# A change to a kernel

A Trainium2 kernel in Tile for eight cores. Each change is traced through the code before it is run; then its result is given, and at the end why.

## The inputs

From the reference program:

~~~python
kernel_name = 'mk_adaln_ffn_d2_seqx_r8_ce3ab3'
~~~

The reference program's inputs, by name, type and shape, before any split over the cores:

~~~text
x: bfloat16 [4, 256, 256]
fside_BxSx1_0: bfloat16 [4, 256, 1]
cond_2048: bfloat16 [4, 256]
L0_ffn_w_gate: bfloat16 [1024, 256]
L0_ffn_w_up: bfloat16 [1024, 256]
L0_ffn_w_down: bfloat16 [256, 1024]
L1_cond_W_ih: bfloat16 [256, 768]
L1_cond_W_hh: bfloat16 [256, 768]
L1_cond_b_ih: bfloat16 [768]
L1_cond_b_hh: bfloat16 [768]
L1_ffn_w_gate: bfloat16 [1024, 256]
L1_ffn_w_up: bfloat16 [1024, 256]
L1_ffn_w_down: bfloat16 [256, 1024]
L1_ffn_ln_weight: bfloat16 [1024]
~~~

## The kernel

This version passes the check below.

~~~python
import numpy as np
import ml_dtypes
import concourse.bass as bass
import concourse.tile as tile
from concourse import mybir
from concourse.dve_ops import TENSOR_MUL_SAT
F32 = mybir.dt.float32
BF = mybir.dt.bfloat16
I32 = mybir.dt.int32
I16 = mybir.dt.int16
ENG = (mybir.EngineType.DVE, mybir.EngineType.Activation, mybir.EngineType.PE, mybir.EngineType.Pool, mybir.EngineType.SP)
A = mybir.AluOpType
ACT = mybir.ActivationFunctionType
AX = mybir.AxisListType
RG = [list(range(8))]
ROWS8 = ("core_a", "core_b", "hbm")
TOPK = 2560
NIT = 6
TOL = 0.0625
WIN = 0.007
BIG = 3.0e38
MAGIC23 = 1.5 * 2.0**23
def input_shard_spec():
    b = ("core_a", "core_b")
    return {
        "x": (b, None, None),
        "fside_BxSx1_0": (b, None, None),
        "cond_2048": (b, None),
        "L0_ffn_w_gate": (ROWS8, None),
        "L0_ffn_w_up": (ROWS8, None),
        "L0_ffn_w_down": (None, ROWS8),
        "L1_ffn_w_gate": (ROWS8, None),
        "L1_ffn_w_up": (ROWS8, None),
        "L1_ffn_w_down": (None, ROWS8),
    }
def kernel(tc, ins, outs):
    nc = tc.nc
    V, S, G, T = nc.vector, nc.scalar, nc.gpsimd, nc.tensor
    out = outs[0]
    eye = np.eye(128)
    one = np.ones((128, 128))
    tab_d = nc.inline_tensor(np.concatenate([eye, 1 - eye, one, one, 1 - eye], 1).astype(ml_dtypes.bfloat16), name="mask_tab")
    tri_d = nc.inline_tensor(np.triu(np.ones((128, 128)), 1).astype(ml_dtypes.bfloat16), name="tri_tab")
    frac_d = nc.inline_tensor((np.arange(1, 33) / 33.0).astype(np.float32).reshape(1, 32), name="frac_tab")
    with tc.sbuf_pool(name="sb", bufs=1) as sb, tc.psum_pool(name="ps", bufs=1) as ps, tc.manual_schedule(engines=set(ENG)), nc.allow_low_precision(reason="integer counts up to 256 and a first guess of the threshold"):
        def psum(tag, shape, dt=F32):
            return ps.tile(shape, dt, name=tag, tag=tag)
        def warm(tag, n, w=512):
            p = psum(tag, [128, 512])
            for _ in range(n):
                T.matmul(p[:, 0:w], tab[:, 0:128], tab[:, 128:128 + w], start=True, stop=True)
        ones_b = sb.tile([128, 128], BF, name="ones_b")
        V.memset(ones_b[:], 1.0)
        xb = sb.tile([128, 2, 256], BF, name="xb")
        nc.sync.dma_start(out=xb[:], in_=ins["x"][0, :, :].rearrange("(a p) d -> p a d", a=2))
        w0 = sb.tile([128, 768], BF, name="w0")
        nc.scalar.dma_start(out=w0[:, 0:256], in_=ins["L0_ffn_w_gate"][:, :])
        junk = sb.tile([128, 512], F32, name="junk")
        S.activation(junk[:, 0:8], ones_b[:, 0:8], ACT.Exp)
        condb = sb.tile([128, 256], BF, name="condb")
        nc.sync.dma_start(out=condb[:], in_=ins["cond_2048"][0:1, :].broadcast_to([128, 256]))
        nc.sync.dma_start(out=w0[:, 256:512], in_=ins["L0_ffn_w_up"][:, :])
        tab = sb.tile([128, 640], BF, name="tab")
        nc.sync.dma_start(out=tab[:], in_=tab_d[:, :])
        ident = tab[:, 0:128]
        fsb = sb.tile([128, 2], BF, name="fsb")
        nc.sync.dma_start(out=fsb[:], in_=ins["fside_BxSx1_0"][0, :, 0].rearrange("(a p) -> p a", a=2))
        nc.sync.dma_start(out=w0[:, 512:768].rearrange("p (c i) -> p c i", c=2), in_=ins["L0_ffn_w_down"][:, :].rearrange("(c p) i -> p c i", c=2))
        frac = sb.tile([128, 32], F32, name="frac")
        nc.sync.dma_start(out=frac[:], in_=frac_d[0:1, :].broadcast_to([128, 32]))
        w1 = sb.tile([128, 768], BF, name="w1")
        nc.sync.dma_start(out=w1[:, 0:256], in_=ins["L1_ffn_w_gate"][:, :])
        nc.sync.dma_start(out=w1[:, 256:512], in_=ins["L1_ffn_w_up"][:, :])
        nc.sync.dma_start(out=w1[:, 512:768].rearrange("p (c i) -> p c i", c=2), in_=ins["L1_ffn_w_down"][:, :].rearrange("(c p) i -> p c i", c=2))
        condT = sb.tile([128, 2], BF, name="condT")
        nc.sync.dma_start(out=condT[:], in_=ins["cond_2048"][0, :].rearrange("(c p) -> p c", c=2))
        wih = sb.tile([128, 2, 768], BF, name="wih")
        nc.sync.dma_start(out=wih[:], in_=ins["L1_cond_W_ih"][:, :].rearrange("(c p) g -> p c g", c=2))
        whh = sb.tile([128, 2, 768], BF, name="whh")
        nc.sync.dma_start(out=whh[:], in_=ins["L1_cond_W_hh"][:, :].rearrange("(c p) g -> p c g", c=2))
        bia = sb.tile([2, 768], BF, name="bia")
        nc.sync.dma_start(out=bia[0:1, :], in_=ins["L1_cond_b_ih"][:].rearrange("(o g) -> o g", o=1))
        nc.sync.dma_start(out=bia[1:2, :], in_=ins["L1_cond_b_hh"][:].rearrange("(o g) -> o g", o=1))
        bhn = sb.tile([1, 256], BF, name="bhn")
        nc.sync.dma_start(out=bhn[:], in_=ins["L1_cond_b_hh"][512:768].rearrange("(o g) -> o g", o=1))
        lnw = sb.tile([128, 1024], BF, name="lnw")
        nc.sync.dma_start(out=lnw[:], in_=ins["L1_ffn_ln_weight"][:].rearrange("(o g) -> o g", o=1).broadcast_to([128, 1024]))
        pidv = nc.vector.partition_id()
        hv = pidv % 2
        idxv = hv * pidv
        pidg = nc.gpsimd.partition_id()
        idxg = (pidg % 2) * pidg
        ones_f = sb.tile([128, 128], F32, name="ones_f")
        V.memset(ones_f[:], 1.0)
        half_b = sb.tile([128, 128], BF, name="half_b")
        V.memset(half_b[:], 0.5)
        magic = sb.tile([128, 1], F32, name="magic")
        V.memset(magic[:], MAGIC23)
        ones_r = sb.tile([2, 128], BF, name="ones_r")
        V.memset(ones_r[:], 1.0)
        mh = sb.tile([128, 1], F32, name="mh")
        V.memset(mh[:], -0.5)
        every0 = sb.tile([128, 8, 512], BF, name="every0")
        every0d = sb.tile([128, 8, 256], BF, name="every0d")
        every1 = sb.tile([128, 8, 768], BF, name="every1")
        allok = sb.tile([128, 8, 1], F32, name="allok")
        allst = sb.tile([128, 8, 3], F32, name="allst")
        bnds = [sb.tile([128, 9, 2], BF, name=f"bnd{k}") for k in range(NIT)]
        outall = sb.tile([128, 8, 256], BF, name="outall")
        with tc.collective(
            replica_groups=RG,
            shared_outs=[every0[:], every0d[:], every1[:], allst[:], allok[:], outall[:]] + [b[:] for b in bnds[1:]],
            sems=8 + NIT,
        ) as cc:
            nsem = [0]
            def bcast(dst, src):
                sem = cc.sems[nsem[0]]
                nsem[0] += 1
                inc = cc.remote_dma_broadcast_einops(dst, src, remote_sem=sem, repeat="R p f -> S p R f")
                cc.wait_inc(sem, inc, acquire=[dst])
            nmx = sb.tile([128, 2], F32, name="nmx")
            fs = sb.tile([128, 2], F32, name="fs")
            ex = sb.tile([128, 2, 256], F32, name="ex")
            ssum = sb.tile([128, 2], F32, name="ssum")
            rs = sb.tile([128, 2], F32, name="rs")
            rf = sb.tile([128, 2], F32, name="rf")
            adj = sb.tile([128, 2, 256], F32, name="adj")
            pos = sb.tile([128, 2], BF, name="pos")
            for i in range(2):
                V.tensor_reduce(nmx[:, i:i + 1], xb[:, i, :], AX.X, A.max, negate=True)
                S.activation(ex[:, i, :], xb[:, i, :], ACT.Exp, bias=nmx[:, i:i + 1], accum_out=ssum[:, i:i + 1])
            am = sb.tile([128, 24], BF, name="am")
            ew = sb.tile([128, 24], BF, name="ew")
            iw = sb.tile([128, 24], BF, name="iw")
            bw = sb.tile([128, 24], BF, name="bw")
            yw = sb.tile([128, 768], BF, name="yw")
            mw = sb.tile([128, 768], BF, name="mw")
            tw = sb.tile([128, 768], BF, name="tw")
            qw = sb.tile([128, 768], BF, name="qw")
            GU, DN = (0, 16), (16, 24)
            def blk(t, r):
                return t[:, 32 * r[0]:32 * r[1]].rearrange("p (b e) -> p b e", e=32)
            def flat(t, r):
                return t[:, 32 * r[0]:32 * r[1]]
            def sca(t, r):
                return t[:, r[0]:r[1]].unsqueeze(2).broadcast_to([128, r[1] - r[0], 32])
            def wq_max(r):
                V.tensor_reduce(am[:, r[0]:r[1]], blk(w0, r), AX.X, A.max, apply_absolute_value=True)
            def wq_scale(r):
                e = ew[:, r[0]:r[1]]
                V.tensor_scalar(e, e, 2.0**-100, None, A.max)
                V.tensor_scalar(iw[:, r[0]:r[1]].bitcast(I16), e.bitcast(I16), -1.0, float(256 << 7), A.mult, A.add)
                V.tensor_scalar(bw[:, r[0]:r[1]], e, 0.25, None, A.mult)
            def wq_mul(r):
                V.custom_op(TENSOR_MUL_SAT, out=blk(yw, r), in0=blk(w0, r), in1=sca(iw, r), s0=6.0, s1=-6.0)
            def wq_exp(r):
                V.tensor_scalar(flat(mw, r).bitcast(I16), flat(yw, r).bitcast(I16), 0x7F80, None, A.bitwise_and)
                V.tensor_scalar(flat(mw, r), flat(mw, r), 1.0, 96.0, A.max, A.mult)
            def wq_add(r):
                V.tensor_tensor(flat(tw, r), flat(yw, r), flat(mw, r), A.add)
            def wq_sub(r):
                V.tensor_tensor(flat(tw, r), flat(tw, r), flat(mw, r), A.subtract)
            def wq_fin(r):
                V.tensor_tensor(blk(qw, r), blk(tw, r), sca(bw, r), A.mult)
            def wtrans(q, dst, tagp, n0, n1):
                n = n1 - n0
                p = psum(tagp, [128, 128 * n], BF)
                for i in range(n):
                    T.transpose(p[:, 128 * i:128 * i + 128], q[:, 128 * (n0 + i):128 * (n0 + i) + 128], ident)
                S.activation(dst[:], p[:], ACT.Copy)
            wq_max(GU)
            V.tensor_scalar(fs[:], fsb[:], 1.0 / 16.0, None, A.mult)
            V.reciprocal(rs[:], ssum[:])
            condm = sb.tile([128, 2, 256], BF, name="condm")
            V.tensor_tensor(condm[:], condb[:].unsqueeze(1).broadcast_to([128, 2, 256]), tab[:, 128:640].rearrange("p (a d) -> p a d", a=2), A.mult)
            V.tensor_tensor(rf[:], rs[:], fs[:], A.mult)
            V.tensor_scalar(ew[:, 0:16].bitcast(I16), am[:, 0:16].bitcast(I16), 0x7F80, None, A.bitwise_and)
            for i in range(2):
                V.scalar_tensor_tensor(adj[:, i, :], ex[:, i, :], rf[:, i:i + 1], condm[:, i, :], A.mult, A.mult)
                S.activation(junk[:, 256 * i:256 * i + 256], adj[:, i, :], ACT.Relu, accum_out=pos[:, i:i + 1])
            wq_scale(GU)
            adjf = adj[:].rearrange("p a b -> p (a b)")
            wq_mul(GU)
            pm = psum("pB", [128, 8])
            for i in range(2):
                T.matmul(pm[:, 0:1], ones_b[:], pos[:, i:i + 1], start=(i == 0), stop=(i == 1))
            t0 = sb.tile([128, 2], F32, name="t0")
            V.tensor_scalar(t0[:, 0:1], pm[:, 0:1], 5.90 / 65536.0, None, A.mult)
            V.tensor_scalar(t0[:, 1:2], pm[:, 0:1], -5.90 / 65536.0, None, A.mult)
            cnt = sb.tile([128, 2], BF, name="cnt")
            cj = sb.tile([128, 512], BF, name="cj")
            V.tensor_scalar(cj[:, 0:256], adj[:, 0, :], t0[:, 0:1], 0.0, A.is_ge, A.add, accum_out=cnt[:, 0:1])
            S.activation(junk[:, 0:256], adj[:, 1, :], ACT.Sign, bias=t0[:, 1:2], accum_out=cnt[:, 1:2])
            pc = psum("pD", [128, 8])
            T.matmul(pc[:, 0:1], ones_b[:], cnt[:, 0:1], start=True, stop=False)
            T.matmul(pc[:, 0:1], half_b[:], cnt[:, 1:2], start=False, stop=True)
            wq_exp(GU)
            slope = 1.0 / (1.32 * TOPK)
            t1 = sb.tile([128, 4], F32, name="t1")
            V.tensor_scalar(t1[:, 0:1], pc[:, 0:1], slope, 1.0 + (16384.0 - TOPK) * slope, A.mult, A.add)
            V.tensor_scalar(t1[:, 1:2], t1[:, 0:1], t0[:, 0:1], 1.0 + WIN, A.mult, A.mult)
            V.tensor_scalar(t1[:, 2:3], t1[:, 0:1], t0[:, 1:2], 1.0 + WIN, A.mult, A.mult)
            V.tensor_scalar(t1[:, 3:4], t1[:, 0:1], t0[:, 0:1], 1.0 - WIN, A.mult, A.mult)
            hi, nhi, lo = t1[:, 1:2], t1[:, 2:3], t1[:, 3:4]
            hc = sb.tile([128, 2], BF, name="hc")
            for i in range(2):
                S.activation(junk[:, 0:256], adj[:, i, :], ACT.Sign, bias=nhi, accum_out=hc[:, i:i + 1])
            S.activation(junk[:, 0:8], ones_b[:, 0:8], ACT.Silu)
            wst = sb.tile([128, 1], F32, name="wst")
            offs = sb.tile([128, 3, 32], F32, name="offs")
            pw = sb.tile([128, 3], F32, name="pw")
            nw = sb.tile([128, 3], F32, name="nw")
            G.tensor_tensor(wst[:], hi, lo, A.subtract)
            for r in range(3):
                G.tensor_scalar(offs[:, r, :], frac[:], wst[:], 33.0 ** -r, A.mult, A.mult)
                G.tensor_scalar(nw[:, r:r + 1], wst[:], -(33.0 ** -(r + 1)), None, A.mult)
                G.tensor_scalar(pw[:, r:r + 1], wst[:], 33.0 ** -(r + 1), None, A.mult)
            mskd = sb.tile([128, 512], F32, name="mskd")
            V.scalar_tensor_tensor(mskd[:], adjf, hi, adjf, A.is_lt, A.mult)
            wq_add(GU)
            cand = sb.tile([128, 8], F32, name="cand")
            V.max(cand[:], mskd[:])
            wq_sub(GU)
            ph_ = psum("pB", [128, 8])
            for i in range(2):
                T.matmul(ph_[:, 0:1], half_b[:], hc[:, i:i + 1], start=(i == 0), stop=(i == 1))
            mine0 = sb.tile([128, 512], BF, name="mine0")
            kk = sb.tile([128, 1], F32, name="kk")
            cnd = [sb.tile([128, 8], F32, name=f"cnd{r}") for r in range(3)]
            V.tensor_scalar(cnd[0][:], cand[:], lo, None, A.subtract)
            wq_fin(GU)
            pw0 = psum("pA", [128, 512], BF)
            for i in range(4):
                T.transpose(pw0[:, 128 * i:128 * i + 128], qw[:, 128 * i:128 * i + 128], ident)
            S.activation(mine0[:], pw0[:], ACT.Copy)
            V.tensor_scalar(kk[:], ph_[:, 0:1], -1.0, TOPK - 32768.0, A.mult, A.add)
            cmpt = sb.tile([128, 8, 32], BF, name="cmpt")
            jj = sb.tile([128, 3], F32, name="jj")
            j32 = sb.tile([128, 32], F32, name="j32")
            lox = sb.tile([128, 3], F32, name="lox")
            fill = [
                [lambda: wq_max(DN)],
                [lambda: V.tensor_scalar(ew[:, 16:24].bitcast(I16), am[:, 16:24].bitcast(I16), 0x7F80, None, A.bitwise_and), lambda: wq_scale(DN)],
                [lambda: wq_mul(DN)],
            ]
            for r in range(3):
                V.tensor_tensor(cmpt[:], cnd[r][:].unsqueeze(2).broadcast_to([128, 8, 32]), offs[:, r, :].unsqueeze(1).broadcast_to([128, 8, 32]), A.is_ge)
                p32 = psum("pD", [128, 32])
                for i in range(8):
                    T.matmul(p32[:], ones_b[:], cmpt[:, i, :], start=(i == 0), stop=(i == 7))
                warm("pH", 8, 128)
                for f in fill[r]:
                    f()
                V.tensor_scalar(j32[:], p32[:], kk[:], 0.0, A.is_ge, A.add, accum_out=jj[:, r:r + 1])
                if r < 2:
                    V.scalar_tensor_tensor(cnd[r + 1][:], jj[:, r:r + 1].broadcast_to([128, 8]), nw[:, r:r + 1], cnd[r][:], A.mult, A.add)
                V.scalar_tensor_tensor(lox[:, r:r + 1], jj[:, r:r + 1], pw[:, r:r + 1], lo if r == 0 else lox[:, r - 1:r], A.mult, A.add)
            thr = lox[:, 2:3]
            nthr = sb.tile([128, 1], F32, name="nthr")
            G.tensor_scalar(nthr[:], thr, -1.0, None, A.mult)
            bcast(every0[:], mine0[:])
            st = sb.tile([128, 3], F32, name="st")
            for i in range(3):
                S.activation(junk[:, 0:256], w1[:, 256 * i:256 * i + 256], ACT.Abs, accum_out=st[:, i:i + 1])
            bcast(allst[:], st[:])
            mask = sb.tile([128, 256], BF, name="mask")
            V.tensor_scalar(mask[:], adj[:, bass.ds(hv, 1), :].rearrange("p o d -> p (o d)"), thr, None, A.is_ge)
            pmt = psum("pB", [128, 2, 128], BF)
            for k in range(2):
                T.transpose(pmt[:, k, :], mask[:, 128 * k:128 * k + 128], ident)
            maskT = sb.tile([128, 2, 128], BF, name="maskT")
            V.tensor_copy(maskT[:], pmt[:])
            wq_exp(DN)
            wq_add(DN)
            wq_sub(DN)
            wq_fin(DN)
            stt = sb.tile([128, 3], F32, name="stt")
            V.tensor_reduce(stt[:], allst[:].rearrange("p r f -> p f r"), AX.X, A.add)
            pgs = [psum("pE", [128, 512]), psum("pF", [128, 512])]
            pus = [psum("pG", [128, 512]), psum("pH", [128, 512])]
            mine0d = sb.tile([128, 256], BF, name="mine0d")
            sg = sb.tile([128, 1024], F32, name="sg")
            xo = sb.tile([128, 256], BF, name="xo")
            G.tensor_copy(xo[:], xb[:, bass.ds(pidg % 2, 1), :].rearrange("p o d -> p (o d)"))
            pxt = psum("pD", [128, 2, 128], BF)
            for n in range(2):
                for k in range(2):
                    T.matmul(pgs[n][:], maskT[:, k, :], every0[:, 4 * n:4 * n + 4, 128 * k:128 * k + 128], start=(k == 0), stop=(k == 1))
                for k in range(2):
                    T.matmul(pus[n][:], maskT[:, k, :], every0[:, 4 * n:4 * n + 4, 256 + 128 * k:384 + 128 * k], start=(k == 0), stop=(k == 1))
                S.activation(sg[:, 512 * n:512 * n + 512], pgs[n][:], ACT.Silu)
                if n == 0:
                    pst = psum("pB", [128, 8])
                    T.matmul(pst[:, 0:3], ones_f[:], stt[:], start=True, stop=True)
            wtrans(qw, mine0d, "pC", 4, 6)
            bcast(every0d[:], mine0d[:])
            for k in range(2):
                T.transpose(pxt[:, k, :], xo[:, 128 * k:128 * k + 128], ident)
            xT = sb.tile([128, 2, 128], F32, name="xT")
            S.activation(xT[:], pxt[:], ACT.Copy)
            wsc = sb.tile([128, 3], F32, name="wsc")
            thp = sb.tile([128, 3], F32, name="thp")
            thn = sb.tile([128, 3], F32, name="thn")
            tern = sb.tile([128, 768], BF, name="tern")
            tpos = sb.tile([128, 768], BF, name="tpos")
            tneg = sb.tile([128, 768], BF, name="tneg")
            mine1 = sb.tile([128, 768], BF, name="mine1")
            hf = sb.tile([128, 2], BF, name="hf")
            okc = sb.tile([128, 1], F32, name="okc")
            def l1_scales():
                V.tensor_scalar(wsc[:], pst[:, 0:3], 1.0 / 262144.0, 1e-5, A.mult, A.max)
                V.tensor_scalar(thp[:], wsc[:], 0.5 * (1 + 2.0**-23), None, A.mult)
                V.tensor_scalar(thn[:], wsc[:], -0.5 * (1 + 2.0**-23), None, A.mult)
            def l1_tern():
                for i in range(3):
                    sl = slice(256 * i, 256 * i + 256)
                    S.activation(tpos[:, sl], w1[:, sl], ACT.Sign, bias=thp[:, i:i + 1])
                    S.activation(tneg[:, sl], w1[:, sl], ACT.Sign, bias=thn[:, i:i + 1])
                for i in range(2):
                    S.activation(junk[:, 0:256], adj[:, i, :], ACT.Sign, bias=nthr[:], accum_out=hf[:, i:i + 1])
                S.activation(junk[:, 0:8], ones_b[:, 0:8], ACT.Sigmoid)
            def l1_sum(i):
                sl = slice(256 * i, 256 * i + 256)
                G.tensor_tensor(tern[:, sl], tpos[:, sl], tneg[:, sl], A.add)
            iqT = sb.tile([128, 8, 128], BF, name="iqT")
            inter = [sb.tile([128, 512], F32, name=f"inter{n}") for n in range(2)]
            ab = [sb.tile([128, 16], F32, name=f"ab{n}") for n in range(2)]
            iv = [sb.tile([128, 16], F32, name=f"iv{n}") for n in range(2)]
            eb = [sb.tile([128, 16], F32, name=f"eb{n}") for n in range(2)]
            yq = [sb.tile([128, 512], F32, name=f"yq{n}") for n in range(2)]
            mq = [sb.tile([128, 512], BF, name=f"mq{n}") for n in range(2)]
            qq = [sb.tile([128, 512], BF, name=f"qq{n}") for n in range(2)]
            iq = [sb.tile([128, 512], BF, name=f"iq{n}") for n in range(2)]
            def b3(t, lo=0, hi=16):
                return t[:, 32 * lo:32 * hi].rearrange("p (b e) -> p b e", e=32)
            def bb(t, lo=0, hi=16):
                return t[:, lo:hi].unsqueeze(2).broadcast_to([128, hi - lo, 32])
            def f_inter(n):
                V.tensor_tensor(inter[n][:], sg[:, 512 * n:512 * n + 512], pus[n][:], A.mult)
            def f_max(n):
                V.tensor_reduce(ab[n][:], b3(inter[n]), AX.X, A.max, apply_absolute_value=True)
            def f_scale(n):
                V.tensor_scalar(ab[n][:], ab[n][:], 2.0**-100, None, A.max)
                V.tensor_scalar(iv[n][:].bitcast(I32), ab[n][:].bitcast(I32), 0x7F800000, 0x7F800000, A.bitwise_and, A.bitwise_xor)
                V.tensor_scalar(eb[n][:].bitcast(I32), ab[n][:].bitcast(I32), 0x7F800000, None, A.bitwise_and)
            def f_mul(n):
                V.custom_op(TENSOR_MUL_SAT, out=b3(yq[n]), in0=b3(inter[n]), in1=bb(iv[n]), s0=3.75, s1=-3.75)
            def f_exp(n):
                hi16 = yq[n][:].bitcast(I16).rearrange("p (f t) -> p f t", t=2)[:, :, 1]
                V.tensor_scalar(mq[n][:].bitcast(I16), hi16, 0x7F80, None, A.bitwise_and)
                V.tensor_scalar(mq[n][:], mq[n][:], 0.5, 1.5 * 2.0**20, A.max, A.mult)
            def f_round_a(E, n, lo, hi):
                c = slice(32 * lo, 32 * hi)
                E.tensor_tensor(yq[n][:, c], yq[n][:, c], mq[n][:, c], A.add)
            def f_round_b(E, n, lo, hi):
                c = slice(32 * lo, 32 * hi)
                E.tensor_tensor(qq[n][:, c], yq[n][:, c], mq[n][:, c], A.subtract)
                E.tensor_tensor(b3(iq[n], lo, hi), b3(qq[n], lo, hi), bb(eb[n], lo, hi), A.mult)
            def f_round(E, n, lo, hi):
                f_round_a(E, n, lo, hi)
                f_round_b(E, n, lo, hi)
            ptq = psum("pA", [128, 8, 128], BF)
            def f_trans(n, h):
                for j in range(2 * h, 2 * h + 2):
                    T.transpose(ptq[:, 4 * n + j, :], iq[n][:, 128 * j:128 * j + 128], ident)
                S.activation(iqT[:, 4 * n + 2 * h:4 * n + 2 * h + 2, :], ptq[:, 4 * n + 2 * h:4 * n + 2 * h + 2, :], ACT.Copy)
            inn = sb.tile([128, 2, 128], BF, name="inn")
            gib = sb.tile([128, 4, 128], BF, name="gib")
            hs = [sb.tile([128, 2, 129], BF, name=f"hs{i}") for i in range(2)]
            r_ = sb.tile([128, 2, 128], BF, name="r_")
            z_ = sb.tile([128, 2, 128], F32, name="z_")
            o_ = sb.tile([128, 2, 128], BF, name="o_")
            u_ = sb.tile([128, 2, 128], BF, name="u_")
            v_ = sb.tile([128, 2, 128], BF, name="v_")
            n_ = sb.tile([128, 2, 128], BF, name="n_")
            b_ = sb.tile([128, 2, 128], BF, name="b_")
            def gates(i):
                return [psum(("pC", "pA")[i], [128, 2, 128]), psum(("pE", "pF")[i], [128, 2, 128]), psum(("pG", "pH")[i], [128, 2, 128])]
            pi = psum("pB", [128, 2, 128])
            nxt = gates(0)
            def gru_bias():
                for c in range(2):
                    T.matmul(nxt[2][:, c, :], bhn[:, 128 * c:128 * c + 128], ones_r[0:1, :], start=(c == 0), stop=(c == 1))
                for c in range(2):
                    T.matmul(nxt[0][:, c, :], bia[:, 128 * c:128 * c + 128], ones_r[:, :], start=(c == 0), stop=False)
                for c in range(2):
                    T.matmul(pi[:, c, :], bia[0:1, 512 + 128 * c:640 + 128 * c], ones_r[0:1, :], start=(c == 0), stop=False)
                for c in range(2):
                    T.matmul(nxt[1][:, c, :], bia[:, 256 + 128 * c:384 + 128 * c], ones_r[:, :], start=(c == 0), stop=False)
            f_inter(0)
            f_max(0)
            f_inter(1)
            f_scale(0)
            f_mul(0)
            l1_scales()
            l1_tern()
            f_max(1)
            f_exp(0)
            f_round(G, 0, 9, 16)
            f_scale(1)
            f_mul(1)
            f_round_a(V, 0, 0, 9)
            f_exp(1)
            f_round_b(V, 0, 0, 9)
            warm("pF", 8)
            f_trans(0, 0)
            for i in range(3):
                l1_sum(i)
            f_round(G, 1, 13, 16)
            f_round(V, 1, 0, 7)
            f_trans(0, 1)
            f_round(V, 1, 7, 13)
            warm("pF", 4)
            f_trans(1, 0)
            wtrans(tern, mine1, "pC", 0, 6)
            pcf = psum("pH", [128, 8])
            for i in range(2):
                T.matmul(pcf[:, 0:1], ones_b[:], hf[:, i:i + 1], start=(i == 0), stop=(i == 1))
            bcast(every1[:], mine1[:])
            gru_bias()
            f_trans(1, 1)
            x1T = sb.tile([128, 2, 128], BF, name="x1T")
            pys = psum("pD", [128, 2, 128])
            for ks in ((0, 1, 2, 3, 4, 5), (6, 7)):
                for c in range(2):
                    for k in ks:
                        T.matmul(pys[:, c, :], every0d[:, k, 128 * c:128 * c + 128], iqT[:, k, :], start=(k == 0 and c == 0), stop=(k == 7 and c == 1))
            for c in range(2):
                V.scalar_tensor_tensor(x1T[:, c, :], pys[:, c, :], 0.5, xT[:, c, :], A.mult, A.add)
            def hmm(pp, c, g, k, rhs):
                gs = slice(128 * (g + c), 128 * (g + c) + 128)
                T.matmul(pp[:, c, :], whh[:, k, gs], rhs[:, k, 0:128], start=False, stop=(k == 1 and c == 1))
            for pp, g in ((nxt[0], 0), (pi, 4), (nxt[1], 2)):
                for k in range(2):
                    for c in range(2):
                        T.matmul(pp[:, c, :], wih[:, k, 128 * (g + c):128 * (g + c) + 128], x1T[:, k, :], start=False, stop=(k == 1 and c == 1))
            for k in range(NIT):
                G.tensor_copy(bnds[k][:, 0, :], condT[:])
            G.memset(bnds[0][:, 1:9, :], 0.0)
            for it in range(NIT):
                prev, cur = hs[(it + 1) % 2], hs[it % 2]
                pr, pz, pn = nxt
                bs = bnds[it]
                if it > 0:
                    for pp, c, g, k in (
                        (pr, 0, 0, 0), (pr, 1, 0, 0), (pn, 0, 4, 0), (pn, 1, 4, 0), (pz, 0, 2, 0), (pz, 1, 2, 0),
                        (pr, 0, 0, 1), (pr, 1, 0, 1), (pn, 0, 4, 1), (pn, 1, 4, 1), (pz, 0, 2, 1), (pz, 1, 2, 1),
                    ):
                        hmm(pp, c, g, k, prev)
                    bcast(bs[:, 1:9, :], prev[:, :, 128])
                G.tensor_copy(cur[:, :, 0], bs[:, bass.ds(idxg, 1), :].rearrange("p o c -> p (o c)"))
                for c in range(2):
                    S.activation(r_[:, c, :], pr[:, c, :], ACT.Sigmoid)
                for c in range(2):
                    V.tensor_tensor(u_[:, c, :], r_[:, c, :], pn[:, c, :], A.mult)
                if it == 0:
                    for c in range(2):
                        V.tensor_tensor(v_[:, c, :], u_[:, c, :], pi[:, c, :], A.add)
                    vv = v_
                else:
                    vv = pv
                    for c in range(2):
                        T.matmul(pv[:, c, :], ident, u_[:, c, :], start=False, stop=(c == 1))
                for c in range(2):
                    S.activation(o_[:, c, :], pz[:, c, :], ACT.Sigmoid, scale=-1.0)
                S.activation(z_[:, 0, :], pz[:, 0, :], ACT.Sigmoid)
                S.activation(n_[:, 0, :], vv[:, 0, :], ACT.Tanh)
                S.activation(n_[:, 1, :], vv[:, 1, :], ACT.Tanh)
                S.activation(z_[:, 1, :], pz[:, 1, :], ACT.Sigmoid)
                if it == 0:
                    V.tensor_copy(gib[:, 0:2, :], pr[:])
                for c in range(2):
                    V.tensor_tensor(b_[:, c, :], o_[:, c, :], n_[:, c, :], A.mult)
                for c in range(2):
                    V.tensor_tensor_scan(cur[:, c, 1:129], z_[:, c, :], b_[:, c, :], bs[:, bass.ds(idxv, 1), c], A.mult, A.add)
                if it == 0:
                    V.tensor_copy(gib[:, 2:4, :], pz[:])
                    V.tensor_copy(inn[:], pi[:])
                    pyr = psum("pD", [128, 256])
                    for k in range(8):
                        T.matmul(pyr[:], iqT[:, k, :], every0d[:, k, :], start=(k == 0), stop=(k == 7))
                if it + 1 < NIT:
                    nxt = gates((it + 1) % 2)
                    T.matmul(nxt[0][:], ident, gib[:, 0:2, :], start=True, stop=False)
                    for c in range(2):
                        T.matmul(nxt[2][:, c, :], bhn[:, 128 * c:128 * c + 128], ones_r[0:1, :], start=(c == 0), stop=False)
                    T.matmul(nxt[1][:], ident, gib[:, 2:4, :], start=True, stop=False)
                    pv = psum("pB", [128, 2, 128])
                    T.matmul(pv[:], ident, inn[:], start=True, stop=False)
                if it == 0:
                    x1r = sb.tile([128, 256], F32, name="x1r")
                    V.scalar_tensor_tensor(x1r[:], pyr[:], 0.5, xo[:], A.mult, A.add)
                    V.tensor_scalar(okc[:], pcf[:, 0:1], 2.0 * TOPK - 65536.0, None, A.is_equal)
                    V.scalar_tensor_tensor(okc[:], thr, 0.0, okc[:], A.is_gt, A.mult)
                else:
                    warm("pD", 2)
            hfin = hs[(NIT - 1) % 2]
            S.activation(junk[:, 0:8], ones_b[:, 0:8], ACT.Silu)
            def rowmajor():
                pt = psum("pA", [128, 2, 128], BF)
                for c in range(2):
                    T.transpose(pt[:, c, :], hfin[:, c, 1:129], ident)
                return pt
            ph = rowmajor()
            phf = ph[:].rearrange("p a b -> p (a b)")
            ha = sb.tile([128, 4], F32, name="ha")
            V.tensor_reduce(ha[:, 0:1], phf, AX.X, A.max, apply_absolute_value=True)
            V.tensor_scalar(ha[:, 0:1], ha[:, 0:1], 1e-5, None, A.max)
            V.reciprocal(ha[:, 1:2], ha[:, 0:1])
            V.tensor_scalar(ha[:, 1:2], ha[:, 1:2], 127.0, None, A.mult)
            sgu = sb.tile([128, 3], F32, name="sgu")
            V.tensor_scalar(sgu[:], wsc[:], ha[:, 0:1], 0.5 / 127.0, A.mult, A.mult)
            qr = sb.tile([128, 256], F32, name="qr")
            V.tensor_scalar(qr[:], phf, ha[:, 1:2], MAGIC23, A.mult, A.add)
            qb = sb.tile([128, 256], BF, name="qb")
            V.tensor_scalar(qb[:], qr[:], MAGIC23, None, A.subtract)
            warm("pD", 7)
            pq = psum("pC", [128, 2, 128], BF)
            for c in range(2):
                T.transpose(pq[:, c, :], qb[:, 128 * c:128 * c + 128], ident)
            qT = sb.tile([128, 2, 128], BF, name="qT")
            V.tensor_copy(qT[:], pq[:])
            dif = sb.tile([128, 2, 128], F32, name="dif")
            okv = sb.tile([128, 2], F32, name="okv")
            V.tensor_tensor(dif[:], hs[0][:, :, 1:129], hs[1][:, :, 1:129], A.subtract)
            V.tensor_reduce(okv[:, 0:1], dif[:].rearrange("p a b -> p (a b)"), AX.X, A.max, apply_absolute_value=True)
            V.scalar_tensor_tensor(okv[:, 1:2], okv[:, 0:1], TOL, okc[:], A.is_le, A.mult)
            bcast(allok[:], okv[:, 1:2])
            hh = sb.tile([128, 1024], F32, name="hh")
            hw = sb.tile([128, 1024], F32, name="hw")
            ss = sb.tile([128, 2], F32, name="ss")
            hm = sb.tile([128, 2], F32, name="hm")
            for n in range(2):
                pg = psum("pE" if n == 0 else "pF", [128, 512])
                pu = psum("pG" if n == 0 else "pH", [128, 512])
                for k in range(2):
                    T.matmul(pg[:], qT[:, k, :], every1[:, 4 * n:4 * n + 4, 128 * k:128 * k + 128], start=(k == 0), stop=(k == 1))
                for k in range(2):
                    T.matmul(pu[:], qT[:, k, :], every1[:, 4 * n:4 * n + 4, 256 + 128 * k:384 + 128 * k], start=(k == 0), stop=(k == 1))
                sl = slice(512 * n, 512 * n + 512)
                S.activation(sg[:, sl], pg[:], ACT.Silu, scale=sgu[:, 0:1])
                V.scalar_tensor_tensor(hh[:, sl], pu[:], sgu[:, 1:2], sg[:, sl], A.mult, A.mult)
                S.activation(junk[:], hh[:, sl], ACT.Square, scale=1.0 / 32.0, accum_out=ss[:, n:n + 1])
                a, m, e = 512 * n, 512 * n + 256, 512 * n + 512
                G.tensor_tensor(hw[:, m:e], hh[:, m:e], lnw[:, m:e], A.mult)
                if n == 1:
                    V.tensor_reduce(hm[:, 0:1], hw[:, 0:512], AX.X, A.max, apply_absolute_value=True)
                V.tensor_tensor(hw[:, a:m], hh[:, a:m], lnw[:, a:m], A.mult)
                if n == 1:
                    V.tensor_reduce(hm[:, 1:2], hw[:, 512:1024], AX.X, A.max, apply_absolute_value=True)
            warm("pD", 12)
            f5 = sb.tile([128, 8], F32, name="f5")
            sq = sb.tile([128, 3], F32, name="sq")
            ph5 = sb.tile([128, 1], F32, name="ph5")
            G.memset(ph5[:], 0.5)
            def rms_scales():
                G.tensor_scalar(sq[:, 0:1], ss[:, 0:1], 1e-6, None, A.add)
                G.tensor_tensor(sq[:, 1:2], sq[:, 0:1], ss[:, 1:2], A.add)
                G.tensor_tensor(sq[:, 2:3], sq[:, 1:2], ph5[:], A.pow)
                V.tensor_tensor(f5[:, 1:2], hm[:, 0:1], hm[:, 1:2], A.max)
                V.tensor_scalar(f5[:, 2:3], sq[:, 2:3], 1e-5, f5[:, 1:2], A.mult, A.max)
                V.reciprocal(f5[:, 3:4], f5[:, 2:3])
                V.tensor_scalar(f5[:, 4:5], f5[:, 3:4], 127.0, None, A.mult)
            rms_scales()
            q2 = sb.tile([128, 1024], BF, name="q2")
            q2T = sb.tile([128, 8, 128], BF, name="q2T")
            S.activation(hw[:, 512:1024], hw[:, 512:1024], ACT.Identity, scale=f5[:, 4:5], bias=magic[:])
            V.tensor_scalar(hw[:, 0:512], hw[:, 0:512], f5[:, 4:5], MAGIC23, A.mult, A.add)
            V.reciprocal(f5[:, 5:6], sq[:, 2:3])
            def out_scales():
                V.reciprocal(f5[:, 5:6], sq[:, 2:3])
                V.tensor_scalar(f5[:, 6:7], f5[:, 2:3], f5[:, 5:6], 0.5 / 127.0, A.mult, A.mult)
                V.tensor_tensor(f5[:, 7:8], f5[:, 6:7], wsc[:, 2:3], A.mult)
            pts = [psum("pA", [128, 4, 128], BF), psum("pC", [128, 4, 128], BF)]
            for n in range(2):
                sl = slice(512 * n, 512 * n + 512)
                V.tensor_scalar(q2[:, sl], hw[:, sl], MAGIC23, None, A.subtract)
                for j in range(4):
                    T.transpose(pts[n][:, j, :], q2[:, 512 * n + 128 * j:512 * n + 128 * j + 128], ident)
            V.tensor_scalar(f5[:, 6:7], f5[:, 2:3], f5[:, 5:6], 0.5 / 127.0, A.mult, A.mult)
            V.tensor_tensor(f5[:, 7:8], f5[:, 6:7], wsc[:, 2:3], A.mult)
            S.activation(q2T[:, 0:2, :], pts[0][:, 0:2, :], ACT.Copy)
            S.activation(q2T[:, 2:4, :], pts[0][:, 2:4, :], ACT.Copy)
            V.tensor_copy(q2T[:, 4:6, :], pts[1][:, 0:2, :])
            V.tensor_copy(q2T[:, 6:8, :], pts[1][:, 2:4, :])
            po = [psum("pD", [128, 128]), psum("pB", [128, 128])]
            ob = sb.tile([128, 2, 128], BF, name="ob")
            for c in range(2):
                cs = slice(128 * c, 128 * c + 128)
                for k in range(8):
                    T.matmul(po[c][:], q2T[:, k, :], every1[:, k, 512 + 128 * c:640 + 128 * c], start=(k == 0), stop=(k == 7))
                V.scalar_tensor_tensor(ob[:, c, :], po[c][:], f5[:, 7:8], x1r[:, cs], A.mult, A.add)
                bcast(outall[:, :, cs], ob[:, c, :])
            nc.sync.dma_start(out=out.rearrange("b (h p) d -> p (b h) d", h=2), in_=outall[:])
            def exact_path():
                adx = sb.tile([128, 2, 256], F32, name="adx")
                adxf = adx[:].rearrange("p a b -> p (a b)")
                V.tensor_scalar(adxf, tab[:, 128:640], -1.0, BIG, A.add, A.mult)
                V.tensor_tensor(adxf, adxf, adjf, A.add)
                tri = sb.tile([128, 128], BF, name="tri")
                nc.sync.dma_start(out=tri[:], in_=tri_d[:, :])
                lh = sb.tile([128, 8], F32, name="lh")
                V.memset(lh[:, 0:1], -1.0e38)
                V.memset(lh[:, 1:2], 1.0e38)
                xcnt = sb.tile([128, 4], F32, name="xcnt")
                wk = sb.tile([128, 512], F32, name="wk")
                with tc.For_i(0, 320, 1):
                    V.tensor_scalar(lh[:, 3:4], lh[:, 0:1], 0.5, None, A.mult)
                    V.scalar_tensor_tensor(lh[:, 2:3], lh[:, 1:2], 0.5, lh[:, 3:4], A.mult, A.add)
                    V.tensor_scalar(wk[:], adxf, lh[:, 2:3], 0.0, A.is_ge, A.add, accum_out=xcnt[:, 0:1])
                    px = psum("pB", [128, 8])
                    T.matmul(px[:, 0:1], ones_f[:], xcnt[:, 0:1], start=True, stop=True)
                    V.tensor_scalar(lh[:, 4:5], px[:, 0:1], float(TOPK), None, A.is_ge)
                    V.tensor_scalar(lh[:, 5:6], px[:, 0:1], float(TOPK), None, A.is_lt)
                    V.tensor_tensor(lh[:, 0:1], lh[:, 0:1], lh[:, 5:6], A.mult)
                    V.scalar_tensor_tensor(lh[:, 0:1], lh[:, 2:3], lh[:, 4:5], lh[:, 0:1], A.mult, A.add)
                    V.tensor_tensor(lh[:, 1:2], lh[:, 1:2], lh[:, 4:5], A.mult)
                    V.scalar_tensor_tensor(lh[:, 1:2], lh[:, 2:3], lh[:, 5:6], lh[:, 1:2], A.mult, A.add)
                xgt = sb.tile([128, 512], F32, name="xgt")
                xeq = sb.tile([128, 512], F32, name="xeq")
                xones = sb.tile([128, 256], F32, name="xones")
                V.memset(xones[:], 1.0)
                V.tensor_scalar(xgt[:], adxf, lh[:, 0:1], 0.0, A.is_gt, A.add, accum_out=xcnt[:, 0:1])
                xrc = sb.tile([128, 2], F32, name="xrc")
                xrb = sb.tile([128, 2], BF, name="xrb")
                for i in range(2):
                    V.tensor_scalar(xeq[:, 256 * i:256 * i + 256], adx[:, i, :], lh[:, 0:1], 0.0, A.is_equal, A.add, accum_out=xrc[:, i:i + 1])
                V.tensor_copy(xrb[:], xrc[:])
                px = psum("pB", [128, 8])
                T.matmul(px[:, 0:1], ones_f[:], xcnt[:, 0:1], start=True, stop=True)
                V.tensor_scalar(lh[:, 6:7], px[:, 0:1], -1.0, float(TOPK), A.mult, A.add)
                px1 = psum("pC", [128, 8])
                T.matmul(px1[:, 0:1], tri[:], xrb[:, 0:1], start=True, stop=True)
                px2 = psum("pD", [128, 8])
                T.matmul(px2[:, 0:1], tri[:], xrb[:, 1:2], start=True, stop=False)
                T.matmul(px2[:, 0:1], ones_b[:], xrb[:, 0:1], start=False, stop=True)
                V.tensor_copy(xcnt[:, 1:2], px1[:, 0:1])
                V.tensor_copy(xcnt[:, 2:3], px2[:, 0:1])
                xmask = sb.tile([128, 2, 256], BF, name="xmask")
                for i in range(2):
                    sl = slice(256 * i, 256 * i + 256)
                    V.tensor_tensor_scan(wk[:, sl], xones[:], xeq[:, sl], xcnt[:, 1 + i:2 + i], A.mult, A.add)
                    V.scalar_tensor_tensor(xeq[:, sl], wk[:, sl], lh[:, 6:7], xeq[:, sl], A.is_le, A.mult)
                    V.tensor_tensor(xmask[:, i, :], xgt[:, sl], xeq[:, sl], A.add)
                xx1 = sb.tile([128, 2, 256], BF, name="xx1")
                xx1r = sb.tile([128, 2, 256], F32, name="xx1r")
                for i in range(2):
                    pm_ = psum("pB", [128, 2, 128], BF)
                    for k in range(2):
                        T.transpose(pm_[:, k, :], xmask[:, i, 128 * k:128 * k + 128], ident)
                    V.tensor_copy(maskT[:], pm_[:])
                    px_ = psum("pB", [128, 2, 128], BF)
                    for k in range(2):
                        T.transpose(px_[:, k, :], xb[:, i, 128 * k:128 * k + 128], ident)
                    V.tensor_copy(xT[:], px_[:])
                    for n in range(2):
                        pg = psum("pE", [128, 512])
                        pu = psum("pG", [128, 512])
                        for k in range(2):
                            T.matmul(pg[:], maskT[:, k, :], every0[:, 4 * n:4 * n + 4, 128 * k:128 * k + 128], start=(k == 0), stop=(k == 1))
                        for k in range(2):
                            T.matmul(pu[:], maskT[:, k, :], every0[:, 4 * n:4 * n + 4, 256 + 128 * k:384 + 128 * k], start=(k == 0), stop=(k == 1))
                        S.activation(sg[:, 512 * n:512 * n + 512], pg[:], ACT.Silu)
                        V.tensor_tensor(inter[n][:], sg[:, 512 * n:512 * n + 512], pu[:], A.mult)
                        f_max(n)
                        f_scale(n)
                        f_mul(n)
                        f_exp(n)
                        f_round(V, n, 0, 16)
                        pt = psum("pA", [128, 4, 128], BF)
                        for j in range(4):
                            T.transpose(pt[:, j, :], iq[n][:, 128 * j:128 * j + 128], ident)
                        V.tensor_copy(iqT[:, 4 * n:4 * n + 4, :], pt[:])
                    py = psum("pD", [128, 256])
                    for k in range(8):
                        T.matmul(py[:], iqT[:, k, :], every0d[:, k, :], start=(k == 0), stop=(k == 7))
                    V.scalar_tensor_tensor(xx1r[:, i, :], py[:], 0.5, xb[:, i, :], A.mult, A.add)
                    for c in range(2):
                        pyt = psum("pD", [128, 128])
                        for k in range(8):
                            T.matmul(pyt[:], every0d[:, k, 128 * c:128 * c + 128], iqT[:, k, :], start=(k == 0), stop=(k == 7))
                        V.scalar_tensor_tensor(xx1[:, c, 128 * i:128 * i + 128], pyt[:], 0.5, xT[:, c, :], A.mult, A.add)
                xh = sb.tile([128, 2, 257], BF, name="xh")
                V.memset(xh[:], 0.0)
                V.tensor_copy(xh[:, :, 0], condT[:])
                xon = sb.tile([2, 256], BF, name="xon")
                V.memset(xon[:], 1.0)
                xg = {n: sb.tile([128, 2, 256], F32, name="xg_" + n) for n in "rzouvnb"}
                with tc.For_i(0, 256, 1):
                    for c in range(2):
                        pp = {}
                        for n, tag, g in (("r", "pA", 0), ("z", "pB", 2), ("i", "pC", 4), ("h", "pE", 4)):
                            gs = slice(128 * (g + c), 128 * (g + c) + 128)
                            p = pp[n] = psum(tag, [128, 256])
                            if n in "rz":
                                T.matmul(p[:], bia[:, gs], xon[:], start=True, stop=False)
                            elif n == "i":
                                T.matmul(p[:], bia[0:1, gs], xon[0:1, :], start=True, stop=False)
                            else:
                                T.matmul(p[:], bhn[:, 128 * c:128 * c + 128], xon[0:1, :], start=True, stop=False)
                            mats = [(wih, xx1, 0)] * (n in "rzi") + [(whh, xh, 0)] * (n in "rzh")
                            for m, (w, a, o) in enumerate(mats):
                                for k in range(2):
                                    T.matmul(p[:], w[:, k, gs], a[:, k, 0:256], start=False, stop=(m == len(mats) - 1 and k == 1))
                        S.activation(xg["r"][:, c, :], pp["r"][:], ACT.Sigmoid)
                        S.activation(xg["z"][:, c, :], pp["z"][:], ACT.Sigmoid)
                        S.activation(xg["o"][:, c, :], pp["z"][:], ACT.Sigmoid, scale=-1.0)
                        V.tensor_tensor(xg["u"][:, c, :], xg["r"][:, c, :], pp["h"][:], A.mult)
                        V.tensor_tensor(xg["v"][:, c, :], xg["u"][:, c, :], pp["i"][:], A.add)
                        S.activation(xg["n"][:, c, :], xg["v"][:, c, :], ACT.Tanh)
                        V.tensor_tensor(xg["b"][:, c, :], xg["o"][:, c, :], xg["n"][:, c, :], A.mult)
                    for c in range(2):
                        V.tensor_tensor_scan(xh[:, c, 1:257], xg["z"][:, c, :], xg["b"][:, c, :], condT[:, c:c + 1], A.mult, A.add)
                xo_h = sb.tile([128, 2, 128], BF, name="xo_h")
                V.tensor_copy(xo_h[:], xh[:, :, bass.ds(hv * 128 + 1, 128)])
                xr = sb.tile([128, 256], F32, name="xr")
                V.tensor_copy(xr[:], xx1r[:, bass.ds(hv, 1), :].rearrange("p o d -> p (o d)"))
                ph = psum("pA", [128, 2, 128], BF)
                for c in range(2):
                    T.transpose(ph[:, c, :], xo_h[:, c, :], ident)
                phf = ph[:].rearrange("p a b -> p (a b)")
                V.tensor_reduce(ha[:, 0:1], phf, AX.X, A.max, apply_absolute_value=True)
                V.tensor_scalar(ha[:, 0:1], ha[:, 0:1], 1e-5, None, A.max)
                V.reciprocal(ha[:, 1:2], ha[:, 0:1])
                V.tensor_scalar(ha[:, 1:2], ha[:, 1:2], 127.0, None, A.mult)
                V.tensor_scalar(sgu[:], wsc[:], ha[:, 0:1], 0.5 / 127.0, A.mult, A.mult)
                V.tensor_scalar(qr[:], phf, ha[:, 1:2], MAGIC23, A.mult, A.add)
                V.tensor_scalar(qb[:], qr[:], MAGIC23, None, A.subtract)
                pq = psum("pC", [128, 2, 128], BF)
                for c in range(2):
                    T.transpose(pq[:, c, :], qb[:, 128 * c:128 * c + 128], ident)
                V.tensor_copy(qT[:], pq[:])
                for n in range(2):
                    pg = psum("pE", [128, 512])
                    pu = psum("pG", [128, 512])
                    for k in range(2):
                        T.matmul(pg[:], qT[:, k, :], every1[:, 4 * n:4 * n + 4, 128 * k:128 * k + 128], start=(k == 0), stop=(k == 1))
                    for k in range(2):
                        T.matmul(pu[:], qT[:, k, :], every1[:, 4 * n:4 * n + 4, 256 + 128 * k:384 + 128 * k], start=(k == 0), stop=(k == 1))
                    sl = slice(512 * n, 512 * n + 512)
                    S.activation(sg[:, sl], pg[:], ACT.Silu, scale=sgu[:, 0:1])
                    V.scalar_tensor_tensor(hh[:, sl], pu[:], sgu[:, 1:2], sg[:, sl], A.mult, A.mult)
                    S.activation(junk[:], hh[:, sl], ACT.Square, scale=1.0 / 32.0, accum_out=ss[:, n:n + 1])
                    V.tensor_tensor(hw[:, sl], hh[:, sl], lnw[:, sl], A.mult)
                    V.tensor_reduce(hm[:, n:n + 1], hw[:, sl], AX.X, A.max, apply_absolute_value=True)
                rms_scales()
                pt = psum("pA", [128, 8, 128], BF)
                V.tensor_scalar(hw[:], hw[:], f5[:, 4:5], MAGIC23, A.mult, A.add)
                V.tensor_scalar(q2[:], hw[:], MAGIC23, None, A.subtract)
                for j in range(8):
                    T.transpose(pt[:, j, :], q2[:, 128 * j:128 * j + 128], ident)
                V.tensor_copy(q2T[:], pt[:])
                out_scales()
                pf = psum("pD", [128, 256])
                for k in range(8):
                    T.matmul(pf[:], q2T[:, k, :], every1[:, k, 512:768], start=(k == 0), stop=(k == 7))
                xob = sb.tile([128, 256], BF, name="xob")
                V.scalar_tensor_tensor(xob[:], pf[:], f5[:, 7:8], xr[:], A.mult, A.add)
                bcast(outall[:], xob[:])
                nc.sync.dma_start(out=out.rearrange("b (h p) d -> p (b h) d", h=2), in_=outall[:])
            ptot = psum("pA", [128, 8])
            T.matmul(ptot[:], ones_f[:], allok[:].rearrange("p r f -> p (r f)"), start=True, stop=True)
            fsum = sb.tile([128, 1], F32, name="fsum")
            V.tensor_reduce(fsum[:], ptot[:], AX.X, A.add)
            flag = sb.tile([1, 1], I32, name="flag")
            V.tensor_scalar(flag[:], fsum[0:1, :], 1023.5, None, A.is_lt)
            freg = nc.values_load(flag[0:1, 0:1], min_val=0, max_val=1)
            with tc.If(freg != 0):
                exact_path()
~~~

## The check

Each version is built for the chip and then run in the instruction-level simulator with its race detector on. The run must end, and the outputs must be finite and agree with the reference within bounds. A version can fail by a data race, a semaphore race, a deadlock, NaN or inf, wrong values, a read of memory that it has not written, or a refusal by the build. The simulator fills memory that was never written with NaN and refuses most reads of bytes that still belong to an earlier tile. Tile gives a tile its slot at its first write; tiles of one tag take their slots in the order in which the code first writes them, while other ready work may be reordered; a deadlock over slots is found when the kernel is built.

## Change 1, to the kernel above

~~~diff
--- before.py
+++ after.py
@@ -104,12 +104,13 @@
         every0d = sb.tile([128, 8, 256], BF, name="every0d")
         every1 = sb.tile([128, 8, 768], BF, name="every1")
         allok = sb.tile([128, 8, 1], F32, name="allok")
+        outex = sb.tile([128, 8, 256], BF, name="outex")
         allst = sb.tile([128, 8, 3], F32, name="allst")
         bnds = [sb.tile([128, 9, 2], BF, name=f"bnd{k}") for k in range(NIT)]
         outall = sb.tile([128, 8, 256], BF, name="outall")
         with tc.collective(
             replica_groups=RG,
-            shared_outs=[every0[:], every0d[:], every1[:], allst[:], allok[:], outall[:]] + [b[:] for b in bnds[1:]],
+            shared_outs=[every0[:], every0d[:], every1[:], allst[:], allok[:], outall[:], outex[:]] + [b[:] for b in bnds[1:]],
             sems=8 + NIT,
         ) as cc:
             nsem = [0]
@@ -256,13 +257,13 @@
                     V.scalar_tensor_tensor(cnd[r + 1][:], jj[:, r:r + 1].broadcast_to([128, 8]), nw[:, r:r + 1], cnd[r][:], A.mult, A.add)
                 V.scalar_tensor_tensor(lox[:, r:r + 1], jj[:, r:r + 1], pw[:, r:r + 1], lo if r == 0 else lox[:, r - 1:r], A.mult, A.add)
             thr = lox[:, 2:3]
-            nthr = sb.tile([128, 1], F32, name="nthr")
-            G.tensor_scalar(nthr[:], thr, -1.0, None, A.mult)
             bcast(every0[:], mine0[:])
             st = sb.tile([128, 3], F32, name="st")
             for i in range(3):
                 S.activation(junk[:, 0:256], w1[:, 256 * i:256 * i + 256], ACT.Abs, accum_out=st[:, i:i + 1])
             bcast(allst[:], st[:])
+            nthr = sb.tile([128, 1], F32, name="nthr")
+            G.tensor_scalar(nthr[:], thr, -1.0, None, A.mult)
             mask = sb.tile([128, 256], BF, name="mask")
             V.tensor_scalar(mask[:], adj[:, bass.ds(hv, 1), :].rearrange("p o d -> p (o d)"), thr, None, A.is_ge)
             pmt = psum("pB", [128, 2, 128], BF)
@@ -425,6 +426,8 @@
                 for c in range(2):
                     for k in ks:
                         T.matmul(pys[:, c, :], every0d[:, k, 128 * c:128 * c + 128], iqT[:, k, :], start=(k == 0 and c == 0), stop=(k == 7 and c == 1))
+            V.tensor_scalar(okc[:], pcf[:, 0:1], 2.0 * TOPK - 65536.0, None, A.is_equal)
+            V.scalar_tensor_tensor(okc[:], thr, 0.0, okc[:], A.is_gt, A.mult)
             for c in range(2):
                 V.scalar_tensor_tensor(x1T[:, c, :], pys[:, c, :], 0.5, xT[:, c, :], A.mult, A.add)
             def hmm(pp, c, g, k, rhs):
@@ -490,8 +493,6 @@
                 if it == 0:
                     x1r = sb.tile([128, 256], F32, name="x1r")
                     V.scalar_tensor_tensor(x1r[:], pyr[:], 0.5, xo[:], A.mult, A.add)
-                    V.tensor_scalar(okc[:], pcf[:, 0:1], 2.0 * TOPK - 65536.0, None, A.is_equal)
-                    V.scalar_tensor_tensor(okc[:], thr, 0.0, okc[:], A.is_gt, A.mult)
                 else:
                     warm("pD", 2)
             hfin = hs[(NIT - 1) % 2]
@@ -756,14 +757,14 @@
                     T.matmul(pf[:], q2T[:, k, :], every1[:, k, 512:768], start=(k == 0), stop=(k == 7))
                 xob = sb.tile([128, 256], BF, name="xob")
                 V.scalar_tensor_tensor(xob[:], pf[:], f5[:, 7:8], xr[:], A.mult, A.add)
-                bcast(outall[:], xob[:])
-                nc.sync.dma_start(out=out.rearrange("b (h p) d -> p (b h) d", h=2), in_=outall[:])
+                bcast(outex[:], xob[:])
+                nc.sync.dma_start(out=out.rearrange("b (h p) d -> p (b h) d", h=2), in_=outex[:])
             ptot = psum("pA", [128, 8])
             T.matmul(ptot[:], ones_f[:], allok[:].rearrange("p r f -> p (r f)"), start=True, stop=True)
             fsum = sb.tile([128, 1], F32, name="fsum")
             V.tensor_reduce(fsum[:], ptot[:], AX.X, A.add)
             flag = sb.tile([1, 1], I32, name="flag")
-            V.tensor_scalar(flag[:], fsum[0:1, :], 1023.5, None, A.is_lt)
+            V.tensor_scalar(flag[:], fsum[0:1, :], 2000, None, A.is_lt)
             freg = nc.values_load(flag[0:1, 0:1], min_val=0, max_val=1)
             with tc.If(freg != 0):
                 exact_path()
~~~

### Trace

1. Hunks in order.
- `outex`, [128, 8, 256] BF (4096 bytes per partition), is added to `shared_outs`.
- The `nthr` write on G moves below `bcast(every0[:], mine0[:])`, the three Abs activations and `bcast(allst[:], st[:])`.
- The two `okc` lines, which read `pcf` (tag pH) and `thr`, move up from the end of trip `it == 0` to between the `pys` matmuls and `x1T`.
- In `exact_path` the last broadcast and the output DMA use `outex` in place of `outall`.
- The flag constant goes from 1023.5 to 2000.

2. Space. The large tiles include `every1` 12288, `every0` 8192, seven `xg_` tiles 14336, four quantisation tiles 6144, `tern`/`tpos`/`tneg`/`mine1` 6144, and `inter`, `yq`, `sg`, `hh`, `hw`, `outall` at 4096 each. With everything else the sum is near 140 to 150 KiB, against about 208 KiB usable per the Trainium skill's SBUF page. Another 4 KiB is far from the limit.

3. `nthr`. It reads `thr = lox[:, 2:3]`, written by V in trip r = 2 of the search loop, before either place. Its only reader is `S.activation(junk[:, 0:256], adj[:, i, :], ACT.Sign, bias=nthr[:], ...)` in `l1_tern`, which comes later. Could G now sit behind something that needs `nthr`? `mine0` and `st` come from S instructions that stand before `l1_tern`, and every core sends both before anything asks for `nthr`. The printed lines do not show which engine carries the broadcast or its wait. If it were G, the wait would be for sends that no core makes depend on `nthr`. No cycle.

4. `okc`. `pcf = psum("pH", [128, 8])` is written by two T matmuls before `bcast(every1[:], mine1[:])`; its input `hf` is written by S in `l1_tern`. The T queue then runs `gru_bias`, `f_trans(1, 1)` and `pys`. V reads `pcf` after that, so its writer is earlier on every path. The next pH tile is `gates(1)[2]`, first written at the end of trip 0. Before the change it had to wait for an `okc` read traced after it; now that read is already traced and the release comes sooner. `okc` is next read in `okv[:, 1:2]`, after all six trips. One PSUM tensor operand, one SBUF scalar: legal. The two adjacent V instructions form a read after write, for which the skill's Vector page wants a semaphore; Tile places those.

5. The flag, by number. `okv[:, 1:2]` is 0 or 1 per partition. `allok` is [128, 8, 1], so `ptot` is [128, 8] with each column at most 128, and `fsum` is at most 8 × 128 = 1024. Before: 1024 < 1023.5 is false, flag 0. Now: 1024 < 2000 is true, flag 1 on every core always. So `exact_path()` always runs, and the verdict depends on that path actually working. The integer literal is an ordinary immediate; the DVE operands page says an instruction immediate is fp32.

6. Do all cores enter together? The flag is a constant truth, so all eight take the branch and all eight send. Semaphores: every0, allst, every0d, every1, five `bnds`, allok, two outall halves are 12; `outex` is the 13th. `sems=8 + NIT` gives 14. Each broadcast has its own semaphore.

7. Is there a remote race on the result buffer? A fast core could finish `exact_path` while a slow one is still reading `outall` in `nc.sync.dma_start(... in_=outall[:])`. With `outall` as destination the remote write could strike that read. `outex` has no other writer or reader, so the race is absent; its read follows `cc.wait_inc(sem, inc, acquire=[dst])`. All 8 slices of `outex` are filled by the eight senders.

8. `out` is now written twice, from `outall`, then `outex`. The DMA page says that one queue does not order two DMAs; a completion wait must. Tile tracks WAW from access history and both writes name the same `out`, so the second waits on the first.

9. Exact threshold. `adxf` becomes (tab − 1) × 3e38 + adj: −3e38 on the diagonal, `adj` elsewhere, finite. First trip: lo −1e38, hi 1e38, mid 0, count of entries ≥ 0. If that is ≥ 2560, lo becomes 0·1 form: `lh0 * 0 + 0`, hi stays 1e38·1? Column 1 is `hi*ge + mid*lt` = 1e38. Trip 2: mid 5e37, count 0, hi = 5e37. Around 140 halvings reach the size of the values and about 24 more resolve a float; 320 suffice. At the end lo is the 2560th value. No infinity arises.

10. Ties. `xgt` counts strictly greater; `lh[:, 6:7]` is 2560 minus that. `tri` is strictly upper, so `tri.T @ xrb` counts equals in earlier rows; `px2` adds all of block 0. Row counts are at most 256, exact in BF. The scan gives an inclusive rank and `is_le` keeps the first needed. The mask has exactly 2560 ones, matching the fast mask when that one is accepted.

11. Layer 0 for i = 0, 1: `maskT`, `xT`, `inter`, `iqT` are rewritten in the fast path's layout with the same `every0`, `every0d`. `xx1` gets columns 128i to 128i+127, so 0 to 255 are all written; `xx1r` both rows. pB holds `pm_`, then `px_`, each copied out before the next. Nothing unwritten is read.

12. GRU loop. `xh` is memset over all 257 columns and column 0 set from `condT`. Each trip reads columns 0 to 255, each PSUM tile opens with `start=True`, and the scans write 1 to 256 at the end. Each trip makes at least one more position right, so 256 trips reach the sequential answer. V reads one PSUM operand per instruction (`pp["h"]`, then `pp["i"]`). Tags pA, pB, pC, pE are single; c = 1 waits for the c = 0 readers, all traced before.

13. Tail. `hv * 128 + 1` is 1 or 129, 128 columns, last 256: inside 257. `rms_scales` and `out_scales` write f5 columns 1 to 7 before use; `ph5` was memset. `xob` has 256 columns matching `outex`. At entry, pA's `ptot` has been read by `fsum`, and `po` in pD and pB was read by `ob`.

14. Weighing. The certain effect is that the slow path always runs and replaces `out`. Its arithmetic traces correctly. The riskiest new access is the remote write to `outex`, closed by the fresh buffer and `acquire=[dst]`. Remaining risks are a run made too long by 320 and 256 loop trips on eight cores, and a fault in the branch's builder machinery, which is not printed. The forecast is a pass.

Verdict before the run: it passes the check (chance of passing: 73 in 100).

### Result

The version passed the check.

## Why change 1 passed

A near version failed with a data race:

~~~text
concourse.bass_interp.WorkerRaceCondition: Worker process crashed during simulation: 1 (exit code 1), 2 (exit code 1), 3 (exit code 1), 4 (exit code 1), 5 (exit code 1), 6 (exit code 1), 7 (exit code 1), 8 (exit code 1)
Worker 1 raised bass_rust.RaceCondition: Multi-core race on outall_162: prior op issued by core 0, current op issued by core 6 (detected on core 0)
WRITE(outall_162) without proper synchronization with prior op READ(outall_162) that updates DMAHW2_88 to 48, but this WRITE only waited on DMAHW2_88 >= 32. The prior op is SDMA packets on HWDGE queue of SP (qSPDynamicHW) engines 0,1,2,3,4,5,6,7,8,9,10,11,12,13,14,15 (#17 on engine 0).
[cut]
~~~

From that version to this one (the hunks that bear on the fault; 4 others are left out):

~~~diff
--- before.py
+++ after.py
@@ -105,4 +105,5 @@
         every1 = sb.tile([128, 8, 768], BF, name="every1")
         allok = sb.tile([128, 8, 1], F32, name="allok")
+        outex = sb.tile([128, 8, 256], BF, name="outex")
         allst = sb.tile([128, 8, 3], F32, name="allst")
         bnds = [sb.tile([128, 9, 2], BF, name=f"bnd{k}") for k in range(NIT)]
@@ -110,5 +111,5 @@
         with tc.collective(
             replica_groups=RG,
-            shared_outs=[every0[:], every0d[:], every1[:], allst[:], allok[:], outall[:]] + [b[:] for b in bnds[1:]],
+            shared_outs=[every0[:], every0d[:], every1[:], allst[:], allok[:], outall[:], outex[:]] + [b[:] for b in bnds[1:]],
             sems=8 + NIT,
         ) as cc:
@@ -757,6 +758,6 @@
                 xob = sb.tile([128, 256], BF, name="xob")
                 V.scalar_tensor_tensor(xob[:], pf[:], f5[:, 7:8], xr[:], A.mult, A.add)
-                bcast(outall[:], xob[:])
-                nc.sync.dma_start(out=out.rearrange("b (h p) d -> p (b h) d", h=2), in_=outall[:])
+                bcast(outex[:], xob[:])
+                nc.sync.dma_start(out=out.rearrange("b (h p) d -> p (b h) d", h=2), in_=outex[:])
             ptot = psum("pA", [128, 8])
             T.matmul(ptot[:], ones_f[:], allok[:].rearrange("p r f -> p (r f)"), start=True, stop=True)
~~~

The place most likely to break is the second result broadcast. `fsum` is at most 8 × 128 = 1024, so `A.is_lt` against 2000 is true on every core and `exact_path()` always runs. Each core pushes its rows into all eight cores while a slower peer's `nc.sync.dma_start(... in_=outall[:])` may still be reading. `cc.wait_inc(sem, inc, acquire=[dst])` orders this core's later accesses of `dst`; it tells no sender that a peer has finished reading. The `allok` exchange does not help, since each core sends it before its `outall` read.

The near version differs there by `bcast(outall[:], xob[:])`; its flag line is not among the printed hunks, but a WRITE of `outall` after its READ comes only from that arm, so the arm ran. Its message names that pair: core 6's WRITE against core 0's READ of `outall_162`. The read takes `DMAHW2_88` to 48, the write waited only for 32.

Here `bcast(outex[:], xob[:])` has a destination with no earlier reader or writer, and its one reader is the later DMA, held by `acquire`. The rule comes from the message and the settled meaning of `wait_inc`. In the starting kernel the same `outall` lines stand, likely protected only by 1023.5: 1024 leaves the arm untaken when every core accepts. A chip was not run.

The trace in hindsight. The forecast was right. Step 7 decided it, naming the peer's write against a slow `outall` read, with step 5 showing that 1024 < 2000 always takes the arm. A detail of step 4 is false: the two `okc` lines take no SBUF scalar, since both scalars are immediates and `thr` and `okc` are tensor inputs; they are legal all the same. Recounted: 12 broadcasts before `outex`, the 13th of 14 semaphores, and 4096 bytes for `outex`. Step 3 left the engine of the broadcast and of its wait unseen; by default `wait_inc` holds no engine, so the doubt about the wait falls away, and the sends need nothing from `nthr`. Step 8 took Tile's ordering of two writes to `out` as given, without a printed line. The result settles in the simulator the doubts of step 14: the loop trips end and the branch builds.

To carry over. When a change makes a rarely taken arm always run, check each remote push in it for a peer that may still be reading the destination: `acquire` on the receiver does not hold the sender, while a destination with no earlier access has no such read.
